# A change to a kernel

A Trainium2 kernel in raw Bass. Each change is traced through the code before it is run; then its result is given, and at the end why.

## The inputs

From the reference program:

~~~python
kernel_name = 'mk_cond_seq_d4_seqx_r8_7e983a'
~~~

The reference program's inputs, by name, type and shape:

~~~text
x: float32 [32, 32, 128]
itok_B_0_15: int32 [32]
itok_B_34_63: int32 [32]
fside_Bx16xSxS_0: float32 [32, 16, 32, 32]
itok_B_0_7: int32 [32]
condB_gatescore: float32 [32]
mask_Bx1xSxS_bk0: bool [32, 1, 32, 32]
L0_cond_down_W: float32 [32, 128]
L0_cond_down_b: float32 [32]
L0_cond_up_W: float32 [128, 32]
L0_cond_up_b: float32 [128]
L0_cond_expert_W: float32 [16, 32, 32]
L0_cond_expert_b: float32 [16, 32]
L0_cond_domain_emb: float32 [16, 32]
L0_cond_ln_gamma: float32 [128]
L0_cond_ln_beta: float32 [128]
L1_cond_W_ada: float32 [128, 256]
L1_cond_b_ada: float32 [256]
L1_cond_Wq: float32 [128, 128]
L1_cond_bq: float32 [128]
L1_cond_Wk: float32 [128, 128]
L1_cond_bk: float32 [128]
L1_cond_Wv: float32 [128, 128]
L1_cond_bv: float32 [128]
L1_cond_Wo: float32 [128, 128]
L1_cond_bo: float32 [128]
L1_cond_W1: float32 [128, 512]
L1_cond_b1: float32 [512]
L1_cond_W2: float32 [512, 128]
L1_cond_b2: float32 [128]
L1_cond_g2: float32 [128]
L1_cond_beta2: float32 [128]
L2_cond_Wi: float32 [8, 128, 512]
L2_cond_bi: float32 [8, 512]
L2_cond_Wo: float32 [8, 512, 128]
L2_cond_bo: float32 [8, 128]
L2_cond_gamma: float32 [8, 128]
L2_cond_beta: float32 [8, 128]
L3_cond_Wq: float32 [128, 128]
L3_cond_bq: float32 [128]
L3_cond_Wk: float32 [128, 128]
L3_cond_bk: float32 [128]
L3_cond_Wv: float32 [128, 128]
L3_cond_bv: float32 [128]
L3_cond_Wo: float32 [128, 128]
L3_cond_bo: float32 [128]
L3_cond_W1: float32 [128, 512]
L3_cond_b1: float32 [512]
L3_cond_W2: float32 [512, 128]
L3_cond_b2: float32 [128]
L3_cond_gamma1: float32 [128]
L3_cond_beta1: float32 [128]
L3_cond_gamma2: float32 [128]
L3_cond_beta2: float32 [128]
~~~

## The kernel

This version passes the check below. Parts that the changes do not touch are left out, as marked.

~~~python
import math
from contextlib import ExitStack
import concourse.bass as bass
from concourse import mybir
F32 = mybir.dt.float32
I32 = mybir.dt.int32
U8 = mybir.dt.uint8
BF16 = mybir.dt.bfloat16
ALU = mybir.AluOpType
ACT = mybir.ActivationFunctionType
AX = mybir.AxisListType
P = 128
B, S, D = 32, 32, 128
NB = P // S
NT = B // NB
J = 2
NU = NT // J
NS = J * NB
TOK = J * P
H, DH = 16, 8
HG = 4
H4 = H // HG
A = 32
E0, E2 = 16, 8
FF = 512
C = FF // P
VW = H4 * DH + H4
SLOTS = 2
W_SLOTS = 6
EPS = 1e-5
EPS2 = 1e-12
NEG = -1e30
TWO_PI = 2 * math.pi
PI_A = 6.28125
PI_B = 0.00193500518798828125
PI_C = TWO_PI - PI_A - PI_B
ROUND = 1.5 * 2.0**23
WARM_UP = 36
COLS = [
# ... lines 40 to 44 left out
COL = {}
# ... lines 46 to 49 left out
NCOL = _at
(C_DOWN_B, C_FREQ, C_PHASE, C_IOTA, C_BV1, C_G2, C_BETA2, C_BV3, C_G31, C_B31, C_G32, C_B32) = range(12)
C_B1_1, C_B1_3 = 12, 16
ROWS = ["g0", "be0", "bqkv1", "bk1", "bv1", "bo1", "b21", "bqkv3", "bk3", "bv3", "bo3", "b23"]
ROW = {n: i * D for i, n in enumerate(ROWS)}
BIAS = {n: i * D for i, n in enumerate(["bq1", "bk1", "bo1", "b21", "bq3", "bk3", "bo3", "b23"])}
N_ROW = len(BIAS) * D
BIAS.update({"bi": N_ROW, "bo2": N_ROW + FF, "gb2": N_ROW + FF + D})
N_BIAS = N_ROW + FF + 3 * D
SPLIT = 3 * 32
CH = 64
AT_EOUT = E2 * FF // CH
AT_ROW = AT_EOUT + E2 * 3 * D // CH
STEPS = """
w_oh0  dve  1600 -    ;
w_ang  dve  2015 -    ;
w_oh2  dve  1150 -    ;
w_ohx  dve  1700 -    ; w_oh2
w_hm   pool 200  -    ;
w_pre  pool 700  -    ;
w_neg  pool 500  -    ;
w_tb   dve  1700 -    ;
w_bc   sp   1500/100 - ; w_tb
w_be   sp   3000/100 - ; w_tb
w_t3   sp   500/3000 - ;
w_silu act  2000 silu ; w_ang
w_sel  pe   2100 -    ; w_oh0
w_selc dve  1300 -    ; w_sel
w_emb  pe   860  -    ; w_silu w_selc
w_embc dve  550  -    ; w_emb
ada    act  900/600 -    ; w_embc@0
fs     sp   500/2000 -    ;
wla    sp   5600/6000 -    ; w_oh2@0
wlb    sp   5600/6000 -    ;
down   pe   450  -    ;
gelu0  act  400  gelu ; down
expert pe   700  -    ; gelu0 w_selc@0
ebias  dve  410  -    ; expert
up     pe   450  -    ; ebias
res0   dve  410  -    ; up
stat_a dve  930  -    ; res0
rstd_a act  560  ln   ; stat_a
norm_a pool 920  -    ; rstd_a
aff_a  pool 1320 -    ; norm_a
stat_b dve  930  -    ; aff_a
rstd_b act  560  ln   ; stat_b
norm_b pool 920  -    ; rstd_b
aff_b  pool 1320 -    ; norm_b ada
tr_b   pe   220  -    ; aff_b
ev_b   act  410  -    ; tr_b
k1     pe   560  -    ; ev_b w_bc@0 w_ohx@0
qv1    pe   1500 -    ; ev_b w_bc@0 w_ohx@0
kex1   dve  1220 -    ; k1 w_hm@0
evqv1  act  620  -    ; qv1
vbd1   pool 1850 -    ; evqv1
sc1    pe   1500 -    ; evqv1 kex1 w_neg@0
sb1    dve  1210 -    ; sc1 fs
mx1    dve  1210 -    ; sb1
sub1   pool 1850 -    ; mx1
exp1   act  1060 ln   ; sub1
pt1    pe   870  -    ; exp1
evpt1  act  1060 -    ; pt1
ctx1   pe   1000 -    ; evpt1 vbd1 w_pre@0
cn1    dve  800  -    ; ctx1
ct1    pe   220  -    ; cn1
evct1  act  500  -    ; ct1
wo1    pe   560  -    ; evct1
res1   dve  410  -    ; wo1
stat_c dve  930  -    ; res1
rstd_c act  560  ln   ; stat_c
norm_c pool 920  -    ; rstd_c
tr_c   pe   220  -    ; norm_c
ev_c   act  590  -    ; tr_c
ff1    pe   1710 -    ; ev_c
act1   act  2000 gas  ; ff1
fo1    pe   1850 -    ; act1
res2   dve  410  -    ; fo1
tr_d   pe   220  -    ; res2
ev_d   act  410  -    ; tr_d
e1     pe   2200 -    ; ev_d wla wlb w_be@0
gelu2  act  1060 gelu ; e1
et     pe   870  -    ; gelu2
evet   dve  1210 -    ; et
e2     pe   1900 -    ; evet
res3   dve  410  -    ; e2
stat_e dve  930  -    ; res3
gb     pe   250  -    ; res3
rstd_e act  560  ln   ; stat_e
norm_e pool 920  -    ; rstd_e
aff_e  dve  820  -    ; norm_e gb
stat_f dve  930  -    ; aff_e
rstd_f act  560  ln   ; stat_f
norm_f pool 920  -    ; rstd_f
tr_f   pe   220  -    ; norm_f
ev_f   act  590  -    ; tr_f
k3     pe   560  -    ; ev_f
qv3    pe   1500 -    ; ev_f
kex3   dve  1220 -    ; k3
evqv3  act  620  -    ; qv3
vbd3   pool 1850 -    ; evqv3
sc3    pe   1500 -    ; evqv3 kex3
mx3    dve  1210 -    ; sc3
sub3   dve  1210 -    ; mx3
exp3   act  1060 ln   ; sub3
pt3    pe   870  -    ; exp3
evpt3  act  1060 -    ; pt3
ctx3   pe   1000 -    ; evpt3 vbd3
cn3    dve  800  -    ; ctx3
ct3    pe   220  -    ; cn3
evct3  act  500  -    ; ct3
wo3    pe   560  -    ; evct3
res4   dve  410  -    ; wo3
stat_g dve  930  -    ; res4
dx     pool 660  -    ; res4
rstd_g act  560  ln   ; stat_g
norm_g pool 920  -    ; rstd_g
tr_g   pe   220  -    ; norm_g
ev_g   act  590  -    ; tr_g
ff3    pe   1710 -    ; ev_g
act3   act  2000 gelu ; ff3
fo3    pe   1850 -    ; act3
qx     pool 1600 -    ; dx
# ... lines 172 to 174 left out
STEP = {}
# ... lines 176 to 179 left out
    STEP[_name] = (_engine, _ns[0], _ns[-1] if len(_ns) > 1 else 0, _table, _deps.split())
DRAIN = {"down": "gelu0", "expert": "ebias", "up": "res0", "tr_b": "ev_b", "k1": "kex1", "qv1": "evqv1",
         "sc1": "sb1", "pt1": "evpt1", "ctx1": "cn1", "ct1": "evct1", "wo1": "res1", "tr_c": "ev_c", "ff1": "act1",
         "fo1": "res2", "tr_d": "ev_d", "e1": "gelu2", "et": "evet", "e2": "res3", "gb": "aff_e", "tr_f": "ev_f",
         "k3": "kex3", "qv3": "evqv3", "sc3": "sub3", "pt3": "evpt3", "ctx3": "cn3", "ct3": "evct3", "wo3": "res4",
         "tr_g": "ev_g", "ff3": "act3", "fo3": "fin"}
PAIRS = {"sc1", "sc3", "pt1", "pt3", "ff1", "ff3", "e1", "et"}
SLOT_USES = {
# ... lines 188 to 193 left out
    "sc": [("sb1", ["pt1"]), ("sub3", ["pt3"])],
# ... lines 195 to 197 left out
TRANSFERS = {"ada": J, "fs": 1}
RINGS = {"fm": 2, "qv": 2}
BANKS = 8
ONCE = [n for n in STEP if n.startswith("w_")]
BANK_SEL, BANK_ONCE = (5, 6), 7
ONCE_BANKS = {5: "w_selc", 6: "w_selc", 7: "w_embc"}
ONCE_SLOTS = {("sc", 0): ("w_embc", 0), ("kex", 0): ("expert", NU - 1), ("hg", 0): ("aff_b", NU // 2 - 1),
              ("hg", 1): ("aff_b", NU - 1)}
BEHIND = {"wlb": ("wla", 0), "wla": ("wlb", 1)}
LOADED_NS = {"w_oh0": 3200, "w_ang": 3400, "w_oh2": 4500, "w_hm": 3500, "w_pre": 3500, "w_neg": 9000, "w_sel": 5200,
             "down": 5000, "res0": 7000, "aff_a": 8000, "w_emb": 9000, "w_tb": 7000, "w_t3": 20000, "wla": 6000,
             "k1": 11000, "expert": 6000}
PRESETS = 4
SIGNAL = 260
DMA_NS = 2000
TABLE_NS = 1300
TABLE_BIAS = 2500
GROUP_NS = 3000
START_NS = 8000
def slot(buf, u):
    if buf in ("wexp_a", "wexp_b"):
        return "wexp", (u * J + (buf == "wexp_b")) % W_SLOTS
    return buf, u % RINGS.get(buf, SLOTS)
def plan():
    succ = {n: [] for n in STEP}
    for n, (_, _, _, _, deps) in STEP.items():
# ... lines 224 to 226 left out
    tail = {}
    for n in reversed(list(STEP)):
        _, ns, land, _, _ = STEP[n]
        tail[n] = ns + land + SIGNAL + max([tail[m] for m in succ[n]], default=0)
# ... lines 231 to 234 left out
    rank = {(n, t): tail[n] - GROUP_NS * t for n in STEP for t in range(NU)}
    end = {}
    owner = {b: ([reader], 0) for b, reader in ONCE_BANKS.items()}
    owner.update({s: ([reader], t) for s, (reader, t) in ONCE_SLOTS.items()})
    bank_of, previous, started, issued, order = {}, {}, {}, {}, []
    left = {e: [(n, t) for n in STEP for t in range(1 if n in ONCE else NU) if STEP[n][0] == e] for e in
            ("pe", "dve", "act", "pool", "sp")}
    free = {e: 0 for e in left}
# ... lines 243 to 245 left out
    def freed(what):
        if what not in owner:
            return 0
        readers, t = owner[what]
        times = [end.get((r, t)) for r in readers]
        return None if None in times else max(times)
    def open_bank(n, at):
        found = []
        if n in PAIRS:
            for i in range(0, BANKS, 2):
                x, y = freed(i), freed(i + 1)
                if x is not None and y is not None:
                    found.append((max(x, y, at), 0, max(x, y), i))
        else:
            for i in range(BANKS):
                x, y = freed(i), freed(i ^ 1)
                if x is not None:
                    found.append((max(x, at), y is not None and y <= at, x, i))
        return min(found, default=None)
    while any(left.values()):
        choice = None
        for e, steps in left.items():
            able, seen = [], set()
            for n, t in steps:
# ... lines 270 to 284 left out
                at = max([free[e], LOADED_NS.get(n, 0)] + [x + SIGNAL for x in inputs + freed_at])
                bank = None
                if n in DRAIN:
                    taken = open_bank(n, at - SIGNAL)
# ... lines 289 to 291 left out
                    at = max(at, taken[2] + SIGNAL)
# ... lines 293 to 300 left out
        e, (at, n, t, bank, switch) = choice
        _, ns, land, tab, _ = STEP[n]
# ... lines 303 to 306 left out
        free[e] = at + ns + TABLE_NS * switch
        end[n, t] = issued[n, t] = free[e]
# ... lines 309 to 314 left out
        before = []
# ... lines 316 to 325 left out
WINDOW = {"act": 500, "dve": 200, "pe": 50}
ORDER, BANK_OF, PREVIOUS, PLANNED, ENDS = plan()
def build(nc, a, out):
    ctx = ExitStack()
    with ctx:
        def sb(name, shape, dt=F32):
            return ctx.enter_context(nc.sbuf_tensor(name, shape, dt))
        def sem(name):
            return ctx.enter_context(nc.semaphore(name))
        ps = ctx.enter_context(nc.psum_tensor("ps", [P, BANKS, 512], F32))
        tab = sb("tab", [P, NCOL])
# ... lines 337 to 343 left out
        mask_neg = sb("mask_neg", [P, NT, S], BF16)
        causal_neg = sb("causal_neg", [P, S], BF16)
        ident_bf = sb("ident_bf", [P, P], BF16)
# ... lines 347 to 352 left out
        def col(name, lo=0, n=None):
            at, w = COL[name]
            return tab[:, at + lo:at + lo + (w if n is None else n)]
        def cvec(i, parts=P):
            at = COL["cvec"][0] + i
            return tab[0:parts, at:at + 1]
        def bias_rows(name, n=D):
            return bias[:, BIAS[name]:BIAS[name] + n]
        def chosen(lo, n):
            return ohx[:].rearrange("r b s -> r (b s)")[:, lo:lo + n]
        ident = col("ident")
# ... lines 364 to 368 left out
        emb = sb("emb", [B, 2 * D])
# ... lines 370 to 373 left out
        x_in = sb("x_in", [P, NT, D])
        res = sb("res", [P, NT, D])
        resb = sb("resb", [P, NT, D])
        nrm = sb("nrm", [P, NT, D])
# ... lines 378 to 381 left out
        mv = sb("mv", [P, NT, 2])
        lnv = sb("lnv", [P, NT])
        rstd = sb("rstd", [P, NT])
        mx = sb("mx", [P, NU, HG * J * H4])
        rsum = sb("rsum", [P, NU, J * H])
        fm = sb("fm", [P, RINGS["fm"], J, HG, P])
        qv = sb("qv", [P, RINGS["qv"], 2, TOK])
        kex = sb("kex", [P, SLOTS, NS, H4, S])
        vbd = sb("vbd", [P, SLOTS, NS * HG, VW])
        sc = sb("sc", [P, SLOTS, HG, J, P])
        pt = sb("pt", [P, SLOTS, HG, J, P])
        hg = sb("hg", [P, SLOTS, C, J, P])
        wexp = sb("wexp", [P, W_SLOTS, NB, 2 * FF])
# ... lines 395 to 398 left out
        adav = hg[:].rearrange("p k c j q -> p (k c j q)").rearrange("p (t n) -> p t n", n=2 * D)
        cx = nrm
        cxt = xt
        done = {name: sem("done_" + name) for name in STEP if STEP[name][0] != "sp" and name not in TRANSFERS}
        loaded = {n: sem("loaded_" + n) for n in
                  ("xt0", "xt1", "x0", "x1", "small", "ident", "tab_ada", "tab1", "tab3", "rows", "experts0", "idx0",
                   "idx1", "idx2", "up33", "ada_b", "bias", "bias_c", "bias_e", "gate", "mask")}
        landed = {n: [sem(f"landed_{n}_{k}") for k in range(slots)] for n, slots in (("ada", NU), ("fs", RINGS["fm"]))}
# ... lines 407 to 413 left out
        half_done = sem("half_done")
        stored = sem("stored")
        def arrived(eng, name, u):
            if name in ("wla", "wlb"):
                for b in range(NB):
                    eng.wait_ge(wl_landed[b], 16 * (u * J + (name == "wlb") + 1))
                return
            k = u % len(landed[name])
            eng.wait_ge(landed[name][k], 16 * TRANSFERS[name] * (u // len(landed[name]) + 1))
        def one(name, u):
            return ps[:, BANK_OF[name, u], :]
        def two(name, u):
            at = BANK_OF[name, u]
            return ps[:, at:at + 2, :].rearrange("p b n -> p (b n)")
        def reuse(eng, name, u):
            for reader, ru in PREVIOUS[name, u]:
                eng.wait_ge(done[reader], ru + 1)
        block = ctx.enter_context(nc.Block())
        @block.sync
        def _(sp):
# ... lines 434 to 456 left out
            for name, engine, u in ORDER:
# ... lines 458 to 461 left out
                if name == "w_t3":
                    sp.dma_start(tab[:, t3:NCOL], a["tab"][:, t3:NCOL]).then_inc(loaded["tab3"], 16)
                elif name == "fs":
                    k = u % RINGS["fm"]
                    sp.dma_start(fm[:, k].rearrange("p j g q -> p j (g q)"),
                                 a["fside"][u * J:(u + 1) * J].rearrange("t p n -> p t n")
                                 ).then_inc(landed["fs"][k], 16)
                elif name in ("wla", "wlb"):
                    t = u * J + (name == "wlb")
# ... lines 471 to 504 left out
        def _(pe):
# ... lines 506 to 508 left out
            halves = [0]
            def transpose(dst, src):
                return pe.transpose(dst, src, ident)
            for name, engine, u in ORDER:
# ... lines 513 to 592 left out
                elif name in ("sc1", "sc3"):
                    pe.wait_ge(done["evqv" + layer], u + 1)
                    pe.wait_ge(done["kex" + layer], u + 1)
                    if u == 0:
                        pe.wait_ge(done["w_neg"], 1)
                    for half in range(2):
                        for g in (half, half + 2):
                            if layer == "1":
                                masked = mask_neg[:, u * J:(u + 1) * J, None, :].broadcast_to([P, J, H4, S])
                            else:
                                masked = causal_neg[:, None, None, :].broadcast_to([P, J, H4, S])
                            pe.matmul(o[:, g * TOK:(g + 1) * TOK].rearrange("p (j h s) -> p j h s", j=J, h=H4),
                                      ident_bf[:], masked, start=True, stop=False)
                        if half:
                            mm.then_inc(half_done, 1)
                            halves[0] += 1
                            pe.wait_ge(half_done, halves[0])
                        for j in range(J):
                            for b in range(NB):
                                for g in (half, half + 2):
                                    i = j * NB + b
                                    mm = pe.matmul(
                                        o[b * S:(b + 1) * S, g * TOK + j * P:g * TOK + (j + 1) * P],
                                        qv[g * S:(g + 1) * S, u % RINGS["qv"], 0, i * S:(i + 1) * S],
                                        kex[g * S:(g + 1) * S, k, i].rearrange("p h s -> p (h s)"),
                                        start=False, stop=(j == J - 1), tile_position=(g * S, b * S))
# ... lines 619 to 690 left out
                elif name == "gb":
                    for j in range(J):
                        mm = pe.matmul(o[:, j * 2 * D:(j + 1) * 2 * D], chosen(u * TOK + j * P, P),
                                       bias_rows("gb2", 2 * D), start=True, stop=True)
                mm.then_inc(done[name], 1)
        @block.scalar
        def _(act):
            chain = [0]
            def link(ins):
                chain[0] += 1
                ins.then_inc(achain, 1)
                act.wait_ge(achain, chain[0])
            def spread(name, parts, n):
                return bass.AP(a[name].tensor, 0, [[0, parts], [1, n]])
# ... lines 705 to 712 left out
            for name, engine, u in ORDER:
# ... lines 714 to 720 left out
                if name == "w_silu":
                    act.wait_ge(done["w_ang"], 1)
                    link(act.activation(silu_t[:], ang[:, 0, :], ACT.Sin))
                    ins = act.activation(silu_t[:], silu_t[:], ACT.Silu)
                    table[0] = "silu"
                elif name == "ada":
                    if u == 0:
                        act.wait_ge(done["w_embc"], 1)
                    for t in range(u * J, (u + 1) * J):
                        act.dma_start(adav[:, t, :], emb[t * NB:(t + 1) * NB, None, :].broadcast_to([NB, S, 2 * D])
                                      ).then_inc(landed["ada"][u], 16)
                    continue
                elif name == "gelu0":
                    act.wait_ge(done["down"], u + 1)
                    table[0] = "gelu"
                    ins = act.activation(hid[:, tl, :].rearrange("p j s -> p (j s)"), one("down", u)[0:A, 0:TOK],
# ... lines 737 to 787 left out
        def _(dve):
            chain = [0]
            def link(ins):
                chain[0] += 1
                ins.then_inc(dchain, 1)
                dve.wait_ge(dchain, chain[0])
# ... lines 794 to 798 left out
            for name, engine, u in ORDER:
# ... lines 800 to 891 left out
                elif name == "aff_e":
                    dve.wait_ge(done["norm_e"], u + 1)
                    dve.wait_ge(done["gb"], u + 1)
                    gb = one("gb", u).rearrange("p (j w d) -> p j w d", j=J, w=2)
                    link(dve.tensor_tensor(nrm[:, tl, :], gb[:, :, 0, :], nrm[:, tl, :], ALU.mult))
                    ins = dve.tensor_tensor(x_in[:, tl, :], gb[:, :, 1, :], nrm[:, tl, :], ALU.add)
# ... lines 898 to 906 left out
                elif name == "sb1":
                    dve.wait_ge(done["sc1"], u + 1)
                    arrived(dve, "fs", u)
                    ins = dve.tensor_tensor(sc[:, k], two("sc1", u).rearrange("p (g j q) -> p g j q", g=HG, j=J),
                                            fm[:, u % RINGS["fm"]].rearrange("p j g q -> p g j q"), ALU.add)
                elif name in ("mx1", "mx3"):
                    dve.wait_ge(done["sb1" if layer == "1" else "sc3"], u + 1)
                    scores = sc[:, k].rearrange("p g j q -> p (g j q)") if layer == "1" else two("sc3", u)
                    ins = dve.tensor_reduce(mx[:, u, :], scores.rearrange("p (n s) -> p n s", s=S), AX.X, ALU.max)
                elif name == "sub3":
                    dve.wait_ge(done["mx3"], u + 1)
                    ins = dve.tensor_tensor(sc[:, k].rearrange("p g j (h s) -> p (g j h) s", h=H4),
                                            two("sc3", u).rearrange("p (n s) -> p n s", s=S),
                                            mx[:, u, :, None].broadcast_to([P, HG * J * H4, S]), ALU.subtract)
# ... lines 921 to 931 left out
                    ins = dve.tensor_copy(hg[:, k].rearrange("p c j q -> p (c j q)"), two("et", u))
# ... lines 933 to 936 left out
                        ins = dve.scalar_tensor_tensor(nrm[:, t, :], one("fo3", u)[:, j * D:(j + 1) * D],
                                                       gate[:, t:t + 1], resb[:, t, :], ALU.mult, ALU.add)
                ins.then_inc(done[name], 1)
        @block.gpsimd
        def _(pool):
            chain = [0]
            def link(ins):
                chain[0] += 1
                ins.then_inc(pchain, 1)
                pool.wait_ge(pchain, chain[0])
            pool.memset(idle_bf[:], 0.0).then_inc(idle_ready, 1)
            pool.memset(bias[:], 0.0).then_inc(bias_clear, 1)
            for name, engine, u in ORDER:
# ... lines 950 to 964 left out
                elif name == "w_neg":
                    pool.wait_ge(loaded["ident"], 16)
                    pool.tensor_copy(ident_bf[:], ident)
                    pool.wait_ge(loaded["tab_ada"], 16)
                    pool.tensor_copy(causal_neg[:], col("causal"))
# ... lines 970 to 972 left out
                elif name.startswith("norm"):
                    pool.wait_ge(done["rstd_" + layer], u + 1)
                    before = x_in if layer == "f" else res
                    for t in tiles:
                        ins = pool.tensor_scalar(nrm[:, t, :], before[:, t, :], mv[:, t, 0:1], rstd[:, t:t + 1],
                                                 ALU.subtract, ALU.mult)
                elif name == "aff_a":
                    pool.wait_ge(done["norm_a"], u + 1)
                    if u == 0:
                        pool.wait_ge(loaded["rows"], 16)
# ... lines 983 to 986 left out
                elif name == "aff_b":
                    pool.wait_ge(done["norm_b"], u + 1)
                    arrived(pool, "ada", u)
                    link(pool.tensor_tensor(nrm[:, tl, :], nrm[:, tl, :], adav[:, tl, 0:D], ALU.mult))
                    ins = pool.tensor_tensor(res[:, tl, :], nrm[:, tl, :], adav[:, tl, D:2 * D], ALU.add)
# ... lines 992 to 999 left out
                elif name == "sub1":
                    pool.wait_ge(done["mx1"], u + 1)
# ... lines 1002 to 1016 left out
def kernel(**inputs):
# ... lines 1018 to 1023 left out
    def cols(a):
        return np.ascontiguousarray(a.reshape(-1, P).T)
    def chunks(w):
        return w.reshape(C, P, -1).transpose(1, 0, 2).reshape(P, -1)
# ... lines 1028 to 1030 left out
    half = D // 2
# ... lines 1032 to 1053 left out
    tab = np.concatenate([parts[n] for n, _ in COLS], 1)
# ... lines 1055 to 1079 left out
    for name, x in laid.items():
        x = np.ascontiguousarray(x)
        arrays[f"in_{name}"] = x
        aps[name] = nc.dram_tensor(f"in_{name}", x.shape, _mybir.dt.from_np(x.dtype), kind="ExternalInput").ap()
    out = nc.dram_tensor("out_0", (NT, P, D), _mybir.dt.float32, kind="ExternalOutput").ap()
    aps["vdram"] = nc.dram_tensor("vdram", (SLOTS, P, D), _mybir.dt.float32, kind="Internal").ap()
# ... lines 1086 to 1089 left out
~~~

## The check

Each version is built for the chip and then run in the instruction-level simulator with its race detector on. The run must end, and the outputs must be finite and agree with the reference within bounds. A version can fail by a data race, a semaphore race, a deadlock, NaN or inf, wrong values, a read of memory that it has not written, or a refusal by the build. The simulator fills memory that was never written with NaN and refuses most reads of bytes that still belong to an earlier tile. The race detector takes semaphore waits and drains, with what follows from them, as order. Queue order serves between TensorE's matmuls and transposes, except in the row-tile case below; on another engine it does not order a compute instruction's write after an earlier compute instruction's read, whatever the distance. It also counts as data races, when nothing orders them, two engines on one PSUM bank and 32-partition quadrant, reads included; two matmuls from different row tiles of one tiling mode into one bank and quadrant; and two Pool instructions in which different Q7 cores both read or both write the same 16 partitions, the cores being counted from each operand's start partition. A wait on an engine's compute instruction covers its earlier compute instructions. Most reads of SBUF or PSUM bytes last written under another tensor's name are refused, padding included.

## Change 1, to the kernel above

~~~diff
--- before.py
+++ after.py
@@ -61,114 +61,116 @@
 AT_EOUT = E2 * FF // CH
 AT_ROW = AT_EOUT + E2 * 3 * D // CH
 STEPS = """
-w_oh0  dve  1600 -    ;
-w_ang  dve  2015 -    ;
-w_oh2  dve  1150 -    ;
-w_ohx  dve  1700 -    ; w_oh2
+w_oh0  dve  1900 -    ;
+w_ang  dve  2100 -    ;
+w_oh2  dve  1050 -    ;
+w_ohx  dve  2800 -    ; w_oh2
 w_hm   pool 200  -    ;
-w_pre  pool 700  -    ;
-w_neg  pool 500  -    ;
-w_tb   dve  1700 -    ;
-w_bc   sp   1500/100 - ; w_tb
-w_be   sp   3000/100 - ; w_tb
+w_pre  pool 600  -    ;
+w_neg  pool 900  -    ;
+w_tb   dve  1400 -    ;
+w_bc   sp   2500/100 - ; w_tb
+w_be   sp   4000/100 - ; w_tb
 w_t3   sp   500/3000 - ;
 w_silu act  2000 silu ; w_ang
-w_sel  pe   2100 -    ; w_oh0
-w_selc dve  1300 -    ; w_sel
+w_sel  pe   2300 -    ; w_oh0
+w_selc dve  1450 -    ; w_sel
 w_emb  pe   860  -    ; w_silu w_selc
-w_embc dve  550  -    ; w_emb
-ada    act  900/600 -    ; w_embc@0
-fs     sp   500/2000 -    ;
-wla    sp   5600/6000 -    ; w_oh2@0
-wlb    sp   5600/6000 -    ;
-down   pe   450  -    ;
-gelu0  act  400  gelu ; down
-expert pe   700  -    ; gelu0 w_selc@0
+w_embc dve  800  -    ; w_emb
+fs     sp   500/1600 -    ;
+fmm    pool 1900 -    ; fs w_neg@0
+wla    sp   5600/5800 -    ; w_oh2@0
+wlb    sp   5600/5800 -    ;
+down   pe   500  -    ;
+gelu0  act  460  gelu ; down
+expert pe   900  -    ; gelu0 w_selc@0
 ebias  dve  410  -    ; expert
 up     pe   450  -    ; ebias
-res0   dve  410  -    ; up
-stat_a dve  930  -    ; res0
-rstd_a act  560  ln   ; stat_a
-norm_a pool 920  -    ; rstd_a
-aff_a  pool 1320 -    ; norm_a
-stat_b dve  930  -    ; aff_a
-rstd_b act  560  ln   ; stat_b
-norm_b pool 920  -    ; rstd_b
-aff_b  pool 1320 -    ; norm_b ada
-tr_b   pe   220  -    ; aff_b
-ev_b   act  410  -    ; tr_b
-k1     pe   560  -    ; ev_b w_bc@0 w_ohx@0
-qv1    pe   1500 -    ; ev_b w_bc@0 w_ohx@0
-kex1   dve  1220 -    ; k1 w_hm@0
-evqv1  act  620  -    ; qv1
-vbd1   pool 1850 -    ; evqv1
-sc1    pe   1500 -    ; evqv1 kex1 w_neg@0
-sb1    dve  1210 -    ; sc1 fs
-mx1    dve  1210 -    ; sb1
-sub1   pool 1850 -    ; mx1
-exp1   act  1060 ln   ; sub1
-pt1    pe   870  -    ; exp1
-evpt1  act  1060 -    ; pt1
-ctx1   pe   1000 -    ; evpt1 vbd1 w_pre@0
+res0   dve  420  -    ; up
+stat_a dve  780  -    ; res0
+rstd_a act  530  ln   ; stat_a
+norm_a dve  800  -    ; rstd_a
+aff_a  pool 1450 -    ; norm_a
+ada    pe   900  -    ; w_embc@0 aff_a
+stat_b dve  780  -    ; aff_a
+rstd_b act  530  ln   ; stat_b
+norm_b dve  800  -    ; rstd_b
+aff_b  dve  860  -    ; norm_b ada
+tr_b   pe   250  -    ; aff_b
+ev_b   act  370  -    ; tr_b
+k1     pe   600  -    ; ev_b w_bc@0 w_ohx@0
+qv1    pe   1650 -    ; ev_b w_bc@0 w_ohx@0
+kex1   dve  1230 -    ; k1 w_hm@0
+evqv1  act  600  -    ; qv1
+vbd1   pool 1890 -    ; evqv1
+sc1    pe   2100 -    ; evqv1 kex1
+sb1    dve  1230 -    ; sc1 fmm
+mx1    dve  1230 -    ; sb1
+sub1   pool 1910 -    ; mx1
+exp1   act  1030 ln   ; sub1
+pt1    pe   960  -    ; exp1
+evpt1  act  1030 -    ; pt1
+ctx1   pe   1200 -    ; evpt1 vbd1 w_pre@0
 cn1    dve  800  -    ; ctx1
-ct1    pe   220  -    ; cn1
-evct1  act  500  -    ; ct1
-wo1    pe   560  -    ; evct1
-res1   dve  410  -    ; wo1
-stat_c dve  930  -    ; res1
-rstd_c act  560  ln   ; stat_c
-norm_c pool 920  -    ; rstd_c
-tr_c   pe   220  -    ; norm_c
-ev_c   act  590  -    ; tr_c
-ff1    pe   1710 -    ; ev_c
-act1   act  2000 gas  ; ff1
-fo1    pe   1850 -    ; act1
-res2   dve  410  -    ; fo1
-tr_d   pe   220  -    ; res2
-ev_d   act  410  -    ; tr_d
-e1     pe   2200 -    ; ev_d wla wlb w_be@0
-gelu2  act  1060 gelu ; e1
-et     pe   870  -    ; gelu2
-evet   dve  1210 -    ; et
-e2     pe   1900 -    ; evet
-res3   dve  410  -    ; e2
-stat_e dve  930  -    ; res3
-gb     pe   250  -    ; res3
-rstd_e act  560  ln   ; stat_e
-norm_e pool 920  -    ; rstd_e
-aff_e  dve  820  -    ; norm_e gb
-stat_f dve  930  -    ; aff_e
-rstd_f act  560  ln   ; stat_f
-norm_f pool 920  -    ; rstd_f
-tr_f   pe   220  -    ; norm_f
-ev_f   act  590  -    ; tr_f
-k3     pe   560  -    ; ev_f
-qv3    pe   1500 -    ; ev_f
-kex3   dve  1220 -    ; k3
-evqv3  act  620  -    ; qv3
-vbd3   pool 1850 -    ; evqv3
-sc3    pe   1500 -    ; evqv3 kex3
-mx3    dve  1210 -    ; sc3
-sub3   dve  1210 -    ; mx3
-exp3   act  1060 ln   ; sub3
-pt3    pe   870  -    ; exp3
-evpt3  act  1060 -    ; pt3
-ctx3   pe   1000 -    ; evpt3 vbd3
+ct1    pe   250  -    ; cn1
+evct1  act  480  -    ; ct1
+wo1    pe   650  -    ; evct1
+res1   dve  420  -    ; wo1
+stat_c dve  780  -    ; res1
+rstd_c act  530  ln   ; stat_c
+norm_c dve  800  -    ; rstd_c
+tr_c   pe   250  -    ; norm_c
+ev_c   act  570  -    ; tr_c
+ff1    pe   1750 -    ; ev_c
+act1   act  1900 gas  ; ff1
+fo1    pe   2100 -    ; act1
+res2   dve  420  -    ; fo1
+tr_d   pe   250  -    ; res2
+ev_d   act  370  -    ; tr_d
+e1     pe   2500 -    ; ev_d wla wlb w_be@0
+gelu2  act  1030 gelu ; e1
+et     pe   960  -    ; gelu2
+evet   dve  1230 -    ; et
+e2     pe   2300 -    ; evet
+res3   dve  420  -    ; e2
+stat_e dve  780  -    ; res3
+gb     pe   300  -    ; res3
+rstd_e act  530  ln   ; stat_e
+norm_e dve  800  -    ; rstd_e
+aff_e  dve  860  -    ; norm_e gb
+stat_f dve  780  -    ; aff_e
+rstd_f act  530  ln   ; stat_f
+norm_f dve  800  -    ; rstd_f
+tr_f   pe   250  -    ; norm_f
+ev_f   act  570  -    ; tr_f
+k3     pe   600  -    ; ev_f
+qv3    pe   1650 -    ; ev_f
+kex3   dve  1230 -    ; k3
+evqv3  act  600  -    ; qv3
+vbd3   pool 1890 -    ; evqv3
+sc3    pe   2100 -    ; evqv3 kex3
+sb3    dve  1230 -    ; sc3
+mx3    dve  1230 -    ; sb3
+sub3   pool 1910 -    ; mx3
+exp3   act  1030 ln   ; sub3
+pt3    pe   960  -    ; exp3
+evpt3  act  1030 -    ; pt3
+ctx3   pe   1200 -    ; evpt3 vbd3
 cn3    dve  800  -    ; ctx3
-ct3    pe   220  -    ; cn3
-evct3  act  500  -    ; ct3
-wo3    pe   560  -    ; evct3
-res4   dve  410  -    ; wo3
-stat_g dve  930  -    ; res4
-dx     pool 660  -    ; res4
-rstd_g act  560  ln   ; stat_g
-norm_g pool 920  -    ; rstd_g
-tr_g   pe   220  -    ; norm_g
-ev_g   act  590  -    ; tr_g
-ff3    pe   1710 -    ; ev_g
-act3   act  2000 gelu ; ff3
-fo3    pe   1850 -    ; act3
-qx     pool 1600 -    ; dx
+ct3    pe   250  -    ; cn3
+evct3  act  480  -    ; ct3
+wo3    pe   650  -    ; evct3
+res4   dve  420  -    ; wo3
+stat_g dve  780  -    ; res4
+rstd_g act  530  ln   ; stat_g
+norm_g dve  800  -    ; rstd_g
+tr_g   pe   250  -    ; norm_g
+ev_g   act  570  -    ; tr_g
+ff3    pe   1750 -    ; ev_g
+act3   act  1900 gelu ; ff3
+fo3    pe   2100 -    ; act3
+dx     pool 720  -    ; res4
+qx     pool 1950 -    ; dx
 fin    dve  600  -    ; fo3 qx
 store  sp   100/300  -    ; fin
 """
@@ -180,8 +182,8 @@
     STEP[_name] = (_engine, _ns[0], _ns[-1] if len(_ns) > 1 else 0, _table, _deps.split())
 DRAIN = {"down": "gelu0", "expert": "ebias", "up": "res0", "tr_b": "ev_b", "k1": "kex1", "qv1": "evqv1",
          "sc1": "sb1", "pt1": "evpt1", "ctx1": "cn1", "ct1": "evct1", "wo1": "res1", "tr_c": "ev_c", "ff1": "act1",
-         "fo1": "res2", "tr_d": "ev_d", "e1": "gelu2", "et": "evet", "e2": "res3", "gb": "aff_e", "tr_f": "ev_f",
-         "k3": "kex3", "qv3": "evqv3", "sc3": "sub3", "pt3": "evpt3", "ctx3": "cn3", "ct3": "evct3", "wo3": "res4",
+         "fo1": "res2", "tr_d": "ev_d", "e1": "gelu2", "et": "evet", "e2": "res3", "gb": "aff_e", "ada": "aff_b", "tr_f": "ev_f",
+         "k3": "kex3", "qv3": "evqv3", "sc3": "sb3", "pt3": "evpt3", "ctx3": "cn3", "ct3": "evct3", "wo3": "res4",
          "tr_g": "ev_g", "ff3": "act3", "fo3": "fin"}
 PAIRS = {"sc1", "sc3", "pt1", "pt3", "ff1", "ff3", "e1", "et"}
 SLOT_USES = {
@@ -191,24 +193,23 @@
     "kex": [("kex1", ["sc1"]), ("kex3", ["sc3"])],
     "qv": [("evqv1", ["sc1", "vbd1"]), ("evqv3", ["sc3", "vbd3"])],
     "vbd": [("vbd1", ["ctx1"]), ("vbd3", ["ctx3"])],
-    "sc": [("sb1", ["pt1"]), ("sub3", ["pt3"])],
+    "sc": [("sb1", ["pt1"]), ("sb3", ["pt3"])],
     "pt": [("evpt1", ["ctx1"]), ("gelu2", ["et"]), ("evpt3", ["ctx3"])],
     "hg": [("act1", ["fo1"]), ("evet", ["e2"]), ("act3", ["fo3"])],
 }
-TRANSFERS = {"ada": J, "fs": 1}
+TRANSFERS = {"fs": 1}
 RINGS = {"fm": 2, "qv": 2}
 BANKS = 8
 ONCE = [n for n in STEP if n.startswith("w_")]
 BANK_SEL, BANK_ONCE = (5, 6), 7
 ONCE_BANKS = {5: "w_selc", 6: "w_selc", 7: "w_embc"}
-ONCE_SLOTS = {("sc", 0): ("w_embc", 0), ("kex", 0): ("expert", NU - 1), ("hg", 0): ("aff_b", NU // 2 - 1),
-              ("hg", 1): ("aff_b", NU - 1)}
+ONCE_SLOTS = {("sc", 0): ("w_embc", 0), ("kex", 0): ("expert", NU - 1)}
 BEHIND = {"wlb": ("wla", 0), "wla": ("wlb", 1)}
-LOADED_NS = {"w_oh0": 3200, "w_ang": 3400, "w_oh2": 4500, "w_hm": 3500, "w_pre": 3500, "w_neg": 9000, "w_sel": 5200,
-             "down": 5000, "res0": 7000, "aff_a": 8000, "w_emb": 9000, "w_tb": 7000, "w_t3": 20000, "wla": 6000,
-             "k1": 11000, "expert": 6000}
+LOADED_NS = {"w_oh0": 2700, "w_ang": 2700, "w_oh2": 2900, "w_hm": 2600, "w_pre": 2600, "w_neg": 9000, "w_sel": 6300,
+             "down": 6000, "res0": 6500, ("down", 2): 10000, "aff_a": 8000, "w_emb": 9000, "w_tb": 8600, "w_t3": 20000,
+             "wla": 12000, "k1": 14000}
 PRESETS = 4
-SIGNAL = 260
+SIGNAL = {"pe": 370, "dve": 70, "act": 100, "pool": 60, "sp": 0}
 DMA_NS = 2000
 TABLE_NS = 1300
 TABLE_BIAS = 2500
@@ -227,7 +228,7 @@
     tail = {}
     for n in reversed(list(STEP)):
         _, ns, land, _, _ = STEP[n]
-        tail[n] = ns + land + SIGNAL + max([tail[m] for m in succ[n]], default=0)
+        tail[n] = ns + land + SIGNAL[STEP[n][0]] + max([tail[m] for m in succ[n]], default=0)
     starts = {}
     for buf, uses in SLOT_USES.items():
         for writer, readers in uses:
@@ -282,14 +283,14 @@
                     inputs.append(issued.get((BEHIND[n][0], t - BEHIND[n][1])))
                 if None in inputs or None in freed_at:
                     continue
-                at = max([free[e], LOADED_NS.get(n, 0)] + [x + SIGNAL for x in inputs + freed_at])
+                at = max([free[e], LOADED_NS.get((n, t), LOADED_NS.get(n, 0) if t == 0 else 0)] + inputs + freed_at)
                 bank = None
                 if n in DRAIN:
-                    taken = open_bank(n, at - SIGNAL)
+                    taken = open_bank(n, at)
                     if taken is None:
                         continue
                     bank = taken[3]
-                    at = max(at, taken[2] + SIGNAL)
+                    at = max(at, taken[2])
                 able.append((at, n, t, bank, e == "act" and tab not in ("-", table)))
             if not able:
                 continue
@@ -305,7 +306,8 @@
         if e == "act" and tab != "-":
             table = tab
         free[e] = at + ns + TABLE_NS * switch
-        end[n, t] = issued[n, t] = free[e]
+        issued[n, t] = free[e]
+        end[n, t] = free[e] + SIGNAL[e]
         if land:
             if e == "sp":
                 dma_free = max(dma_free, free[e])
@@ -341,9 +343,7 @@
         idx2 = sb("idx2", [SPLIT, B], I32)
         gate = sb("gate", [P, NT])
         mask_u8 = sb("mask_u8", [P, NT * S], U8)
-        mask_neg = sb("mask_neg", [P, NT, S], BF16)
-        causal_neg = sb("causal_neg", [P, S], BF16)
-        ident_bf = sb("ident_bf", [P, P], BF16)
+        mask_neg = sb("mask_neg", [P, NT, S])
         idle_bf = sb("idle_bf", [P, P], BF16)
         bias = sb("bias", [SPLIT, N_BIAS], BF16)
         raw = sb("raw", [P, 3, CH])
@@ -396,14 +396,13 @@
         experts0 = early[0:E0 + 1, 0:A * A + 2 * A]
         ada_b = early[0:B, A * A + 2 * A:A * A + 2 * A + 2 * D]
         wsel = kex[0:A, 0].rearrange("p i h s -> p (i h s)").rearrange("a (o b) -> a o b", b=B)
-        adav = hg[:].rearrange("p k c j q -> p (k c j q)").rearrange("p (t n) -> p t n", n=2 * D)
         cx = nrm
         cxt = xt
-        done = {name: sem("done_" + name) for name in STEP if STEP[name][0] != "sp" and name not in TRANSFERS}
+        done = {name: sem("done_" + name) for name in STEP if STEP[name][0] != "sp" and name != "fs"}
         loaded = {n: sem("loaded_" + n) for n in
                   ("xt0", "xt1", "x0", "x1", "small", "ident", "tab_ada", "tab1", "tab3", "rows", "experts0", "idx0",
                    "idx1", "idx2", "up33", "ada_b", "bias", "bias_c", "bias_e", "gate", "mask")}
-        landed = {n: [sem(f"landed_{n}_{k}") for k in range(slots)] for n, slots in (("ada", NU), ("fs", RINGS["fm"]))}
+        landed = {n: [sem(f"landed_{n}_{k}") for k in range(slots)] for n, slots in (("fs", RINGS["fm"]),)}
         wl_landed = [sem(f"wl_landed_{b}") for b in range(NB)]
         idle_ready = sem("idle_ready")
         preset = sem("preset")
@@ -506,7 +505,7 @@
             pe.wait_ge(idle_ready, 1)
             for _ in range(WARM_UP):
                 pe.matmul(ps[:, BANK_ONCE, 0:P], idle_bf[:], idle_bf[:], start=True, stop=True)
-            halves = [0]
+            scored = [0]
             def transpose(dst, src):
                 return pe.transpose(dst, src, ident)
             for name, engine, u in ORDER:
@@ -593,29 +592,19 @@
                 elif name in ("sc1", "sc3"):
                     pe.wait_ge(done["evqv" + layer], u + 1)
                     pe.wait_ge(done["kex" + layer], u + 1)
-                    if u == 0:
-                        pe.wait_ge(done["w_neg"], 1)
-                    for half in range(2):
-                        for g in (half, half + 2):
-                            if layer == "1":
-                                masked = mask_neg[:, u * J:(u + 1) * J, None, :].broadcast_to([P, J, H4, S])
-                            else:
-                                masked = causal_neg[:, None, None, :].broadcast_to([P, J, H4, S])
-                            pe.matmul(o[:, g * TOK:(g + 1) * TOK].rearrange("p (j h s) -> p j h s", j=J, h=H4),
-                                      ident_bf[:], masked, start=True, stop=False)
-                        if half:
-                            mm.then_inc(half_done, 1)
-                            halves[0] += 1
-                            pe.wait_ge(half_done, halves[0])
+                    for n, g in enumerate((0, 2, 1, 3)):
+                        if n >= 2:
+                            scored[0] += 1
+                            pe.wait_ge(half_done, scored[0])
                         for j in range(J):
                             for b in range(NB):
-                                for g in (half, half + 2):
-                                    i = j * NB + b
-                                    mm = pe.matmul(
-                                        o[b * S:(b + 1) * S, g * TOK + j * P:g * TOK + (j + 1) * P],
-                                        qv[g * S:(g + 1) * S, u % RINGS["qv"], 0, i * S:(i + 1) * S],
-                                        kex[g * S:(g + 1) * S, k, i].rearrange("p h s -> p (h s)"),
-                                        start=False, stop=(j == J - 1), tile_position=(g * S, b * S))
+                                i = j * NB + b
+                                mm = pe.matmul(o[b * S:(b + 1) * S, g * TOK + j * P:g * TOK + (j + 1) * P],
+                                               qv[g * S:(g + 1) * S, u % RINGS["qv"], 0, i * S:(i + 1) * S],
+                                               kex[g * S:(g + 1) * S, k, i].rearrange("p h s -> p (h s)"),
+                                               start=True, stop=True, tile_position=(g * S, b * S))
+                        if n < 2:
+                            mm.then_inc(half_done, 1)
                 elif name in ("pt1", "pt3"):
                     pe.wait_ge(done["exp" + layer], u + 1)
                     for g in range(HG):
@@ -688,6 +677,13 @@
                                                hg[:, k, c, j, b * S:(b + 1) * S],
                                                wexp[:, t % W_SLOTS, b, FF + c * D:FF + (c + 1) * D],
                                                start=False, stop=(c == C - 1), tile_position=(0, b * S))
+                elif name == "ada":
+                    if u == 0:
+                        pe.wait_ge(done["w_embc"], 1)
+                        pe.wait_ge(loaded["ident"], 16)
+                    for j, t in enumerate(tiles):
+                        row_of = tab[0:B, t * NB:(t + 1) * NB, None].broadcast_to([B, NB, S])
+                        mm = pe.matmul(o[:, j * 2 * D:(j + 1) * 2 * D], row_of, emb[:], start=True, stop=True)
                 elif name == "gb":
                     for j in range(J):
                         mm = pe.matmul(o[:, j * 2 * D:(j + 1) * 2 * D], chosen(u * TOK + j * P, P),
@@ -723,13 +719,6 @@
                     link(act.activation(silu_t[:], ang[:, 0, :], ACT.Sin))
                     ins = act.activation(silu_t[:], silu_t[:], ACT.Silu)
                     table[0] = "silu"
-                elif name == "ada":
-                    if u == 0:
-                        act.wait_ge(done["w_embc"], 1)
-                    for t in range(u * J, (u + 1) * J):
-                        act.dma_start(adav[:, t, :], emb[t * NB:(t + 1) * NB, None, :].broadcast_to([NB, S, 2 * D])
-                                      ).then_inc(landed["ada"][u], 16)
-                    continue
                 elif name == "gelu0":
                     act.wait_ge(done["down"], u + 1)
                     table[0] = "gelu"
@@ -889,12 +878,20 @@
                     link(ins)
                     for t in tiles:
                         ins = dve.bn_aggr(mv[:, t, :], bn[:, t, :])
-                elif name == "aff_e":
-                    dve.wait_ge(done["norm_e"], u + 1)
-                    dve.wait_ge(done["gb"], u + 1)
-                    gb = one("gb", u).rearrange("p (j w d) -> p j w d", j=J, w=2)
+                elif name.startswith("norm"):
+                    dve.wait_ge(done["rstd_" + layer], u + 1)
+                    before = x_in if layer == "f" else res
+                    for t in tiles:
+                        ins = dve.tensor_scalar(nrm[:, t, :], before[:, t, :], mv[:, t, 0:1], rstd[:, t:t + 1],
+                                                 ALU.subtract, ALU.mult)
+                elif name in ("aff_b", "aff_e"):
+                    rows_of = "ada" if name == "aff_b" else "gb"
+                    dve.wait_ge(done["norm_" + layer], u + 1)
+                    dve.wait_ge(done[rows_of], u + 1)
+                    gb = one(rows_of, u).rearrange("p (j w d) -> p j w d", j=J, w=2)
+                    after = res if name == "aff_b" else x_in
                     link(dve.tensor_tensor(nrm[:, tl, :], gb[:, :, 0, :], nrm[:, tl, :], ALU.mult))
-                    ins = dve.tensor_tensor(x_in[:, tl, :], gb[:, :, 1, :], nrm[:, tl, :], ALU.add)
+                    ins = dve.tensor_tensor(after[:, tl, :], gb[:, :, 1, :], nrm[:, tl, :], ALU.add)
                 elif name in ("kex1", "kex3"):
                     dve.wait_ge(done["k" + layer], u + 1)
                     if name == "kex1" and u == 0:
@@ -906,18 +903,20 @@
                         hm8[:, None, :, None].broadcast_to([P, NS, H4, S]), ALU.mult)
                 elif name == "sb1":
                     dve.wait_ge(done["sc1"], u + 1)
-                    arrived(dve, "fs", u)
+                    dve.wait_ge(done["fmm"], u + 1)
                     ins = dve.tensor_tensor(sc[:, k], two("sc1", u).rearrange("p (g j q) -> p g j q", g=HG, j=J),
                                             fm[:, u % RINGS["fm"]].rearrange("p j g q -> p g j q"), ALU.add)
-                elif name in ("mx1", "mx3"):
-                    dve.wait_ge(done["sb1" if layer == "1" else "sc3"], u + 1)
-                    scores = sc[:, k].rearrange("p g j q -> p (g j q)") if layer == "1" else two("sc3", u)
-                    ins = dve.tensor_reduce(mx[:, u, :], scores.rearrange("p (n s) -> p n s", s=S), AX.X, ALU.max)
-                elif name == "sub3":
-                    dve.wait_ge(done["mx3"], u + 1)
+                elif name == "sb3":
+                    dve.wait_ge(done["sc3"], u + 1)
+                    if u == 0:
+                        dve.wait_ge(loaded["tab_ada"], 16)
                     ins = dve.tensor_tensor(sc[:, k].rearrange("p g j (h s) -> p (g j h) s", h=H4),
                                             two("sc3", u).rearrange("p (n s) -> p n s", s=S),
-                                            mx[:, u, :, None].broadcast_to([P, HG * J * H4, S]), ALU.subtract)
+                                            col("causal")[:, None, :].broadcast_to([P, HG * J * H4, S]), ALU.add)
+                elif name in ("mx1", "mx3"):
+                    dve.wait_ge(done["sb" + layer], u + 1)
+                    ins = dve.tensor_reduce(mx[:, u, :], sc[:, k].rearrange("p g j (h s) -> p (g j h) s", h=H4), AX.X,
+                                            ALU.max)
                 elif name in ("cn1", "cn3"):
                     dve.wait_ge(done["ctx" + layer], u + 1)
                     p8 = one("ctx" + layer, u)[:, 0:J * HG * VW].rearrange("p (n w) -> p n w", n=J * HG)
@@ -963,19 +962,9 @@
                         vbd[:].rearrange("p k n w -> p (k n) w")[:, :, H4 * DH:VW],
                         col("seq_mask")[:, None, :].broadcast_to([P, SLOTS * NS * HG, H4]))
                 elif name == "w_neg":
-                    pool.wait_ge(loaded["ident"], 16)
-                    pool.tensor_copy(ident_bf[:], ident)
-                    pool.wait_ge(loaded["tab_ada"], 16)
-                    pool.tensor_copy(causal_neg[:], col("causal"))
                     pool.wait_ge(loaded["mask"], 16)
                     ins = pool.tensor_scalar(mask_neg[:].rearrange("p t k -> p (t k)"), mask_u8[:], NEG, None,
                                              ALU.mult)
-                elif name.startswith("norm"):
-                    pool.wait_ge(done["rstd_" + layer], u + 1)
-                    before = x_in if layer == "f" else res
-                    for t in tiles:
-                        ins = pool.tensor_scalar(nrm[:, t, :], before[:, t, :], mv[:, t, 0:1], rstd[:, t:t + 1],
-                                                 ALU.subtract, ALU.mult)
                 elif name == "aff_a":
                     pool.wait_ge(done["norm_a"], u + 1)
                     if u == 0:
@@ -984,11 +973,12 @@
                     offset = rows[:, None, D:2 * D].broadcast_to([P, J, D])
                     link(pool.tensor_tensor(nrm[:, tl, :], nrm[:, tl, :], gain, ALU.mult))
                     ins = pool.tensor_tensor(res[:, tl, :], nrm[:, tl, :], offset, ALU.add)
-                elif name == "aff_b":
-                    pool.wait_ge(done["norm_b"], u + 1)
-                    arrived(pool, "ada", u)
-                    link(pool.tensor_tensor(nrm[:, tl, :], nrm[:, tl, :], adav[:, tl, 0:D], ALU.mult))
-                    ins = pool.tensor_tensor(res[:, tl, :], nrm[:, tl, :], adav[:, tl, D:2 * D], ALU.add)
+                elif name == "fmm":
+                    arrived(pool, "fs", u)
+                    slot_fm = fm[:, u % RINGS["fm"]].rearrange("p j g (h s) -> p j (g h) s", h=H4)
+                    for j, t in enumerate(tiles):
+                        ins = pool.tensor_tensor(slot_fm[:, j], slot_fm[:, j],
+                                                 mask_neg[:, t, None, :].broadcast_to([P, H, S]), ALU.add)
                 elif name in ("vbd1", "vbd3"):
                     pool.wait_ge(done["evqv" + layer], u + 1)
                     n = NS * HG
@@ -997,8 +987,8 @@
                         qv[:, u % RINGS["qv"], 1, :].rearrange("p (n d) -> p n d", d=DH)[:, :, None, :].broadcast_to(
                             [P, n, H4, DH]),
                         col("seq_mask")[:, None, :, None].broadcast_to([P, n, H4, DH]), ALU.mult)
-                elif name == "sub1":
-                    pool.wait_ge(done["mx1"], u + 1)
+                elif name in ("sub1", "sub3"):
+                    pool.wait_ge(done["mx" + layer], u + 1)
                     every = sc[:, k].rearrange("p g j (h s) -> p (g j h) s", h=H4)
                     ins = pool.tensor_tensor(every, every, mx[:, u, :, None].broadcast_to([P, HG * J * H4, S]),
                                              ALU.subtract)
~~~

### Trace

1. Hunks in order.
- STEPS: new costs. `norm_*` and `aff_b` move from Pool to DVE, `ada` moves from an ACT DMA to PE, `fmm` is a new Pool step, `sb3` is a new DVE step, and `sub3` moves to Pool.
- DRAIN and SLOT_USES: `ada` is drained by `aff_b`, `sc3` by `sb3`; slot `sc` is first written by `sb3`.
- TRANSFERS, ONCE_SLOTS, LOADED_NS, SIGNAL and plan(): the `hg` loan disappears and signal costs become per engine.
- Buffers: `mask_neg` becomes F32; `causal_neg`, `ident_bf` and `adav` go.
- Semaphores: `done` now includes `ada`, `fmm` and `sb3`; `landed` keeps only `fs`.
- PE: `sc1/sc3` lose the mask matmuls and count `half_done` twice per step; `ada` selects rows with a matmul.
- ACT: `ada` DMAs removed.
- DVE: norms, `aff_b`, `sb3`, and `mx` from `sc`.
- Pool: `w_neg` shrinks, norms and `aff_b` leave, `fmm` arrives, and `sub3` joins `sub1`.

2. Space. `mask_neg` is 8 * 32 * 4 = 1024 bytes per partition. The three old bf16 buffers held 512 + 64 + 256 = 832. Growth is 192 bytes and the total cannot be formed.

3. Do the score matmuls collide across row tiles? TOK is 256, so `g` 0 and 1 fill the first bank and `g` 2 and 3 the second. The order is 0, 2, 1, 3. Groups 0 and 2 run on row tiles 0 and 64 in different banks. Before `g=1` stands `pe.wait_ge(half_done, scored[0])`, and the last matmul of `g=0` carries an increment. Before `g=3` the wait asks for the increment of `g=2`. In the first step the waits are for 1 and 2. In the fourth step executed they are for 7 and 8, with six earlier increments. In the eighth they are for 15 and 16.

4. Can `g=2`'s increment meet the wait for 1 before `g=0` ends? The Trainium skill's TensorE page says matmuls start and complete in program order, so the first increment is `g=0`'s. The same bank is therefore guarded in both pairs. The left-out PE lines cannot be inspected for another use of `half_done` or `halves`.

5. Does `start=True` on each score matmul destroy sums? Each matmul writes one 32-partition quadrant and 128 columns with `stop=True`; nothing accumulates afterwards. `first_mm` clears bits and keeps the data of other columns. For j=0 and j=1 the columns are disjoint. The values stand.

6. PE `ada`. `row_of` is [32, 4, 32], thus K=32 and M=128; `emb[:]` is [32, 256]; two outputs fill 512 fp32 columns, one bank. `w_embc` and `ident` are waited for at the first trip. It requires `ident` at column 0 of `tab`; COLS is left out, so that offset is not judged. `aff_b` waits for `done["ada"]` and reads one PSUM tensor per instruction, which is legal on VectorE.

7. Do the moved norms race on `nrm`, `res` or `mv`? `norm_b` waits for `rstd_b`, which by the dependency list follows `stat_b` and `aff_a`. `aff_b` waits for `norm_b`, links its multiply, then overwrites `res`. The wait on `norm_b` also covers the earlier DVE reads of `res` by `stat_b`. `stat_c` later follows through `res1`, so `norm_b`'s read of `mv` is behind it. These accesses are ordered.

8. Layer 3 scores. `sb3` waits for `sc3`, and on u=0 for `tab_ada`, which holds `causal` as the removed copy's wait showed. Shapes are [P, 32, 32] on all three operands. `mx3` waits for `sb3`, and `sub3` for `mx3`. The in-place subtraction on Pool touches SBUF only. The bank of `sc3` is free after `sb3`, because `mx3` now reads `sc`.

9. `fmm` shapes and ring. `slot_fm[:, j]` is [P, 16, 32] and the mask broadcast is [P, 16, 32]. The fs DMA is waited for by `arrived(pool, "fs", u)`: u=0 slot 0 at 16, u=1 slot 1 at 16, u=2 slot 0 at 32, u=3 slot 1 at 32. `sb1` waits for `done["fmm"]`. The left-out SLOT_USES entry presumably makes `fs` wait for `sb1`; it is not needed for what follows.

10. Who orders the other input of `fmm`? `w_neg` writes `mask_neg` through `pool.tensor_scalar(mask_neg[:]...)` and ends with an increment of `done["w_neg"]`. The old PE reader had `pe.wait_ge(done["w_neg"], 1)`; the diff removes it. The new reader is on Pool and its whole prologue is `arrived(pool, "fs", u)`. That waits for a DMA from the SP queue, which depends on no Pool instruction at u=0. The `w_neg@0` in STEPS shapes the plan and emits no wait in the printed branch.

11. Could another Pool wait stand between the two and cover `w_neg`? A `link` would, since a wait on a later Pool instruction covers earlier ones. The first printed one is in `aff_a`. By the plan's costs, `w_neg` runs from 9000 to 9900 at the earliest. `w_sel` cannot start before 6300 and ends near 8970 with its signal; `w_selc` ends near 10490, `expert` near 11760, and `aff_a` cannot start before about 16000. `fmm` at u=0 can go at about 12100. The choice rule is left out, but an idle Pool makes `fmm` 0 follow `w_neg` well before `aff_a`. `vbd1` and `sub1` are later still.

12. Does queue order serve instead? It serves for TensorE only under the check. This kernel closes same-engine read-after-write pairs by `link` or by a `done` wait, as in `aff_a` and `mx1`. The Trainium skill's GPSIMD page says completion does not hold back the next Pool instruction; its measured stale read concerns different cores, while here each core reads its own partitions. The chip may thus give right values, yet the detector has no wait or drain ordering write before read. At u=1 the same applies. Lines 950 to 964 of Pool are partly left out (kernel), so a generic wait there is unseen.

13. Weighing. Scores, `ada`, norms and `sb3` are closed by their waits. The one open access is `fmm`'s read of `mask_neg` after `w_neg` on Pool, which no printed wait orders. It is met early, before any value can be compared. The forecast is a data race on `mask_neg`. The remaining doubt is whether the detector accepts Pool order for a read after a write by the same cores.

Verdict before the run: it fails with a data race (chance of passing: 30 in 100).

### Result

The version was refused by the build.

~~~text
AssertionError: matmul: the stationary operand (lhsT) lowers to [[3560, 32], [1, 4], [0, 32]], which must be a [K, M] pattern with exactly one free dimension (got 3 dims including the partition dim); slice or rearrange lhsT so its free dims merge (the compiler back end: "RHS AP can only have one free dimension")
  line 1076, in kernel: build(nc, aps, out)
  line 503, in build: @block.tensor
  line 686, in _: mm = pe.matmul(o[:, j * 2 * D:(j + 1) * 2 * D], row_of, emb[:], start=True, stop=True)
~~~

## Trying a fix

The build refuses the stationary operand `row_of`. In [[3560, 32], [1, 4], [0, 32]], the pair [3560, 32] is the K=32 partitions, [1, 4] the NB columns, and [0, 32] the repeat over S. Steps 1 and 0 cannot merge, so two free dimensions remain, though one is allowed. The added `broadcast_to([B, NB, S])` set this off; step 6 checked only K and M. A repair needs one free dimension without a new buffer of unknown room. One matmul per column b repeats that column over S and writes partitions b*S to (b+1)*S through column tile (0, b*S). Taking it from `ident` also removes the unseen offset. No other printed added stationary operand has two free dimensions. Step 10's separate gap, which the refusal hid, gets its missing `w_neg` wait in `fmm`.

~~~diff
--- before.py
+++ after.py
@@ -683,6 +683,8 @@
                         pe.wait_ge(loaded["ident"], 16)
                     for j, t in enumerate(tiles):
-                        row_of = tab[0:B, t * NB:(t + 1) * NB, None].broadcast_to([B, NB, S])
-                        mm = pe.matmul(o[:, j * 2 * D:(j + 1) * 2 * D], row_of, emb[:], start=True, stop=True)
+                        for b in range(NB):
+                            row_of = ident[0:B, t * NB + b, None].broadcast_to([B, S])
+                            mm = pe.matmul(o[b * S:(b + 1) * S, j * 2 * D:(j + 1) * 2 * D], row_of, emb[:],
+                                           start=True, stop=True, tile_position=(0, b * S))
                 elif name == "gb":
                     for j in range(J):
@@ -975,4 +977,6 @@
                     ins = pool.tensor_tensor(res[:, tl, :], nrm[:, tl, :], offset, ALU.add)
                 elif name == "fmm":
+                    if u == 0:
+                        pool.wait_ge(done["w_neg"], 1)
                     arrived(pool, "fs", u)
                     slot_fm = fm[:, u % RINGS["fm"]].rearrange("p j g (h s) -> p j (g h) s", h=H4)
~~~

Each stationary operand is now 32 partitions by one free dimension of 32 with step 0. Eight matmuls per `ada` use row tile 0 and four separate quadrants, so no row tiles collide; the last increment covers all eight. No buffer grows. The `w_neg` wait precedes the first mask read, and the plan puts `w_neg` first, so it should not deadlock. Doubt remains over the zero-step weight load and faults in left-out lines that the refusal hid. Passing is somewhat likelier. Chance of passing: 66 in 100.

The patched version passed the check.

The patched version passed, but was not run on a chip. The patch removes what the build refused: every stationary operand of `ada` has one free dimension. It gives up one 128-column matmul per tile for four of 32. Repeating the columns in SBUF first would also give one free dimension, but it needs a buffer. The `w_neg` wait was not tested alone, and left-out Pool lines may already order the two, so its need is unproven. "step 6 checked only K and M" is false: the step also checked the 512 output columns and the waits.

## Why change 1 failed

The rule comes from the build's message: `lhsT` "must be a [K, M] pattern with exactly one free dimension". Two free dims, each with a count above 1, merge only if the outer step equals the inner step times the inner count. Before the change, `ada` was a DMA from `emb` and had no stationary operand. The mask matmuls gave their broadcast `masked` as the moving operand, with the plain `ident_bf[:]` as the stationary one.

On a chip. The build refuses this version, so no program exists and nothing reaches a chip.

The trace in hindsight. Step 6 went wrong. It wrote "`row_of` is [32, 4, 32], thus K=32 and M=128" and went on to waits and bank size. It multiplied the free counts and assumed that any pattern with 128 entries can be stationary. The printed neighbour `gb` takes its stationary operand from `chosen`, which flattens first and slices one run.

Step 13 ranked a race first, though a refused operand is met before any detector. The wait that steps 10 to 12 found missing from the printed lines, for `fmm` reading `mask_neg` after `w_neg`, was never judged by a run: the build refused the failing version, and the patched version already has `pool.wait_ge(done["w_neg"], 1)`.

To carry over. When a change feeds a broadcast or multi-dim view to a matmul, write the [step, count] pairs of the stationary operand and check that its free dims merge into one; a correct product of counts is not enough.
